# A change to a kernel

A Trainium2 kernel in raw Bass. Each change is traced through the code before it is run; then its result is given, and at the end why.

## The inputs

From the reference program:

~~~python
kernel_name = 'mk_vit_tower_d1_tok_img1024_r4_7b8331'
~~~

The reference program's inputs, by name, type and shape:

~~~text
x: float32 [8, 512, 256, 4]
L0_tok_weight: float32 [256, 4]
L0_tok_weighted_sum: float32 [256, 256]
L0_attn_qkv_w: float32 [768, 256]
L0_attn_qkv_b: float32 [768]
L0_attn_out_w: float32 [256, 256]
L0_attn_out_b: float32 [256]
L0_ffn_Wg: float32 [256, 8]
L0_ffn_bg: float32 [8]
L0_ffn_W1: float32 [8, 256, 1024]
L0_ffn_b1: float32 [8, 1024]
L0_ffn_W2: float32 [8, 1024, 256]
L0_ffn_b2: float32 [8, 256]
~~~

## The kernel

This version passes the check below. Parts that the changes do not touch are left out, as marked.

~~~python
from contextlib import ExitStack
import concourse.bass as bass
from concourse import mybir
F32 = mybir.dt.float32
F32R = mybir.dt.float32r
F16 = mybir.dt.float16
I32 = mybir.dt.int32
ALU = mybir.AluOpType
ACT = mybir.ActivationFunctionType
AX = mybir.AxisListType
P = 128
BATCHES = 8
TOKENS = 512
TT = TOKENS // P
D = 256
DK = D // P
TAPS = 4
XK = D * TAPS // P
HEADS = 16
HD = D // HEADS
GROUPS = HEADS // 4
QKV = 3 * D
EXPERTS = 8
HIDDEN = 1024
HM = HIDDEN // P
CHUNKS = EXPERTS * HM
LAG = 3
HBUFS = 4
UNITS = GROUPS * TT
LN_EPS = 1e-5
NORM_EPS = 1e-12
SCORE_SCALE = HD ** -0.5
ONE_BITS = 127 << 23
EXPONENT = 0x7F800000
RSQRT_GUESS = 0x5F1FFFF9
FIRST_STEP = 0.703952253
FIRST_GAP = 2.38924456
THIRD = 0.375
TOP = 2.0 ** 14
FLOOR = 2.0 ** -40
def attention_order(alone=False, first_ffn=False):
    steps = []
    mix, sooner, att_at = (FIRST_MIX, 1.5, FIRST_ATT) if first_ffn else (MIX, 0.0, range(TT))
    for t in range(TT):
        steps += [(mix[t - 1] - 0.05 if t else 0.3, "split", t), (mix[t], "mix", t),
                  (9.0 - sooner + 1.5 * t, "ln1_turn", t), (10.55 - sooner + 1.5 * t, "qkv", t),
                  (10.6 - sooner + 1.5 * t, "rotate", t),
                  (UNIT[max(t - 1, 0)] + 0.1 * min(t, 1) - 0.6 * sooner, "unit", t),
                  (UNIT[t] + 0.3 - 0.6 * sooner, "stack", t)]
    steps += [(6.8, "ln1", 0), (15.7 - sooner, "qk_norm", 0), (24.0, "out_bias", 0)]
    if alone:
        early = ["mix_weights 0", "split_half 0", "mix_weights 1", "split_half 1", "split 1", "split 2",
                 "projections 0", "mix 0", "split 3", "mix 1", "ln1_half 0", "mix 2", "mix 3", "ln1_turn 0", "ln1_turn 1",
                 "ln1_half 1", "qkv 0", "rotate 0", "ln1_turn 2", "qkv 1", "rotate 1", "ln1_turn 3", "qkv 2",
                 "rotate 2", "qkv 3", "rotate 3", "qk_norm 0", "unit 0", "unit 1", "stack 0", "unit 2", "stack 1",
                 "key_turn 0", "key_copy 0", "unit 3", "stack 2", "key_turn 1", "key_copy 1", "stack 3", "key_turn 2",
                 "key_copy 2", "key_turn 3", "key_copy 3", "projections 1"]
        steps = [(0.1 * k, name.split()[0], int(name.split()[1])) for k, name in enumerate(early)]
        steps.append((30.0, "out_bias", 0))
    first = 25.6
    for n in range(2 * UNITS):
        steps.append((first + PACE * n, "scores", n))
    for u in range(UNITS):
        steps.append((first + PACE * min(2 * u + 3, 2 * UNITS) + 1e-6, "weigh", u))
    for g in range(GROUPS):
        steps += [(first + PACE * (8 * (g + 1) + 1) + 0.15, "out_copy", g),
                  (first + PACE * (8 * (g + 1) + 3) + 0.2, "out_turn", g)]
    tail = first + PACE * (2 * UNITS + 4) + 1
    for t in range(TT):
        steps += [(tail + att_at[t], "att_turn", t), (tail + att_at[t] + 1.1, "project", t), (tail + 7.6 + 0.8 * t, "ln2_turn", t),
                  (tail + 8.5 + 0.8 * t, "logits", t)]
    steps += [(tail + 5.2, "ln2", 0), (tail + 11.2, "gates", 0), (tail + 12.7, "gates_turn", 0),
              (tail + 13.7, "bias2", 0)]
    steps.sort(key=lambda s: s[0])
    return steps
PACE = 0.66
MIX = [2.1, 3.5, 4.9, 6.3]
FIRST_MIX = [3.6, 4.3, 5.2, 6.3]
FIRST_ATT = [0.0, 1.7, 2.5, 3.4]
UNIT = [18.55, 19.4, 20.2, 21.0]
PIECES = 4
def bodies():
    attention = attention_order()
    prep = []
    for e in range(2, EXPERTS):
        start = HM * (e - 1)
        at = {2: (None, -7.5, -4.4, -4.0, 0.2, 0.9, 3.2, 3.9),
              3: (-3.8, -1.0, -0.5, -0.3, 0.3, 1.1, 3.3, 4.1)}.get(e, (0.6, 2.0, 2.8, 3.0, 4.0, 4.8, 5.6, 6.4))
        stages = [("maxima", 2 * e), ("maxima", 2 * e + 1), ("share", e), ("scales", e)]
        stages += [("parts", PIECES * e + p) for p in range(PIECES)]
        prep += [(start + when, *stage) for when, stage in zip(at, stages) if when is not None]
    def merge(waiting, done=0):
        waiting, order = sorted(waiting, key=lambda s: s[0]), []
        for c in range(CHUNKS + LAG):
            if c < CHUNKS:
                if c >= done:
                    order.append(("f1", c))
                while waiting and waiting[0][0] < c + 0.5:
                    order.append(waiting.pop(0)[1:])
            else:
                while waiting:
                    order.append(waiting.pop(0)[1:])
            if c >= LAG:
                order.append(("f2", c - LAG))
                if (c - LAG) % HM == HM - 1:
                    order.append(("acc", (c - LAG) // HM))
            while waiting and waiting[0][0] < c + 1:
                order.append(waiting.pop(0)[1:])
        return order
    between = {("scores", 0): [("maxima", 0), ("maxima", 1), ("reduce", 0), ("scales", 0),
                               ("parts", 0), ("parts", 1), ("parts", 2), ("parts", 3)],
               ("scores", 12): [("maxima", 2), ("maxima", 3), ("reduce", 1), ("scales", 1), ("parts", 4), ("parts", 5)],
               ("scores", 20): [("parts", 6), ("parts", 7)], ("scores", 28): [("maxima", 4)],
               ("scores", 10): [("stack_b2", 0)],
               ("logits", TT - 1): [("f1", 0)],
               ("gates", 0): [("f1", 1), ("f1", 2)],
               ("gates_turn", 0): [("f1", 3)]}
    first = []
    for step in attention_order(alone=True):
        first += [step[1:]] + between.get(step[1:], [])
    return first, merge(attention_order(first_ffn=True) + prep, done=4), merge(attention), merge([])
def exps_first(order):
    order = list(order)
    for k in range(len(order) - 1):
        if order[k][0] == "f1" and order[k + 1][0] in ("scores", "gates"):
            order[k], order[k + 1] = order[k + 1], order[k]
    return order
class Signal:
    def __init__(self, sem, per_batch):
        self.sem, self.per_batch = sem, per_batch
    def at(self, batch, count):
        return batch * self.per_batch + count
def wait(eng, signal, batch, count):
    value = signal.at(batch, count)
    if not (isinstance(value, int) and value <= 0):
        eng.wait_ge(signal.sem, value)
class Chain:
    def __init__(self, sem):
        self.sem, self.count = sem, 0
    def link(self, eng, ins):
        ins.then_inc(self.sem, 1)
        self.count += 1
        eng.wait_ge(self.sem, self.count)
def build(nc, x_t, mix_w, mix_sum_t, qkv_w_t, qkv_b, out_w_t, out_b, gate_w, gate_b, w1, b1_t, w2, b2,
          rope_cos, rope_sin, unit, out):
    first_order, second_order, merged, last_order = bodies()
    w1_parts = nc.dram_tensor("w1_parts", [EXPERTS, P, 2, DK, HIDDEN], F16, kind="Internal").ap()
    w2_parts = nc.dram_tensor("w2_parts", [EXPERTS, P, 2, HM, D], F16, kind="Internal").ap()
    with ExitStack() as ctx:
        def sb(name, shape, dt=F32):
            return ctx.enter_context(nc.sbuf_tensor(name, shape, dt))
        def bank(name):
            return ctx.enter_context(nc.psum_tensor(name, [P, 512], F32))
        def two_banks(name):
            return ctx.enter_context(nc.psum_tensor(name, [P, 2, 512], F32))
        def sem(name):
            return ctx.enter_context(nc.semaphore(name))
        def signal(name, per_batch):
            return Signal(sem(name), per_batch)
        ident = sb("ident", [P, P])
        mix = sb("mix", [P, 2, XK, D], F32R)
        qkvw = sb("qkvw", [P, 2, DK, QKV], F32R)
        outw = sb("outw", [P, 2, DK, D], F32R)
        qkvb = sb("qkvb", [P, QKV])
        outb = sb("outb", [P, D])
        gatew = sb("gatew", [P, DK, EXPERTS])
        gateb = sb("gateb", [P, EXPERTS])
        b2raw = sb("b2raw", [3 * EXPERTS, D])
        b2sb = sb("b2sb", [3 * EXPERTS, D], F32R)
        b2low = sb("b2low", [3 * EXPERTS, 1])
        b1raw = sb("b1raw", [P, EXPERTS, HM])
        b1s = sb("b1s", [P, EXPERTS, HM])
        cos = sb("cos", [P, TT, HD])
        sin = sb("sin", [P, TT, HD])
        unscale = sb("unscale", [P, EXPERTS])
        raw = sb("raw", [P, 4096])
        w1s = [sb(f"w1s{i}", [P, 2, DK, HIDDEN], F16) for i in range(2)]
        w2s = [sb(f"w2s{i}", [P, 2, HM, D], F16) for i in range(2)]
        xraw = [sb(f"xraw{i}", [P, XK, P]) for i in range(2)]
        resid = sb("resid", [P, TT, D])
        normed = sb("normed", [P, TT, D])
        turned_h = sb("turned_h", [P, 2, DK, P], F32R)
        turned_l = sb("turned_l", [P, 2, DK, P], F32R)
        qk = sb("qk", [P, TT, 2 * D])
        tmp_a = sb("tmp_a", [P, 2 * D])
        tmp_b = sb("tmp_b", [P, 2 * D])
        stack = sb("stack", [P, 2, HEADS, 4, HD], F16)
        qt = sb("qt", [P, HEADS // 2, TOKENS], F16)
        kt = sb("kt", [P, HEADS // 2, TOKENS], F16)
        v1 = sb("v1", [P, TT, HEADS, 2, HD])
        probs = [sb(f"probs{i}", [P, 4, TOKENS]) for i in range(2)]
        xh = sb("xh", [P, XK, P], F32R)
        xl = sb("xl", [P, XK, P], F32R)
        spare_w1 = w1s[1][:].rearrange("p a k n -> p (a k n)").bitcast(F32).rearrange("p (i k t) -> p i k t", i=2, t=P)
        odd_x = [[outw[:, i].rearrange("p k n -> p (k n)").rearrange("p (k t) -> p k t", t=P) for i in range(2)],
                 [w[:].rearrange("p i k t -> p (i k) t") for w in (turned_h, turned_l)]]
        units_at = probs[1]
        stacks = [stack, probs[1][:, 2:4, :].rearrange("p j t -> p (j t)").bitcast(F16)
                  .rearrange("p (a h s d) -> p a h s d", a=2, h=HEADS, s=4)]
        more_stacks = w1s[1][:].rearrange("p a k n -> p (a k n)").rearrange("p (i a h s d) -> p i a h s d", i=2, a=2,
                                                                            h=HEADS, s=4)
        squares = [probs[0][:, t, :] for t in range(TT)]
        osb = tmp_b
        att = normed
        stats = sb("stats", [P, TT, 2, 3])
        mean = sb("mean", [P, TT])
        var = sb("var", [P, TT])
        gap = sb("gap", [P, TT])
        ss = sb("ss", [P, TT, 2 * HEADS])
        y1 = sb("y1", [P, TT * 2 * HEADS])
        y2 = sb("y2", [P, TT * 2 * HEADS])
        y3 = sb("y3", [P, TT * 2 * HEADS])
        rc = sb("rc", [P, TT, 4])
        wide = sb("wide", [P, 2, DK, P])
        lg = sb("lg", [P, TT, EXPERTS])
        eg = sb("eg", [P, TT, EXPERTS])
        pg = sb("pg", [P, TT, EXPERTS])
        wg = sb("wg", [P, TT, EXPERTS])
        wg3 = sb("wg3", [P, TT, 3, EXPERTS], F32R)
        turned_gates = sb("turned_gates", [P, TOKENS], F32R)
        wt = turned_gates[0:3 * EXPERTS, :]
        x16s = [sb(f"x16_{i}", [P, 2, DK, TOKENS], F16) for i in range(2)]
        gws = [sb(f"gw{i}", [P, TT, EXPERTS]) for i in range(2)]
        accs = [sb(f"acc{i}", [P, TT, D]) for i in range(2)]
        h32 = [sb(f"h32_{i}", [P, TOKENS]) for i in range(2)]
        hh = [sb(f"hh{i}", [P, TOKENS], F16) for i in range(HBUFS)]
        hl = [sb(f"hl{i}", [P, TOKENS], F16) for i in range(HBUFS)]
        mx = sb("mx", [P, 3])
        mxr = sb("mxr", [P, 3])
        bound = sb("bound", [P, 2])
        pow2 = sb("pow2", [P, 2])
        inv2 = sb("inv2", [P, 2])
        scl = sb("scl", [P, 2])
        both_s = two_banks("bank_s")
        bank_s = [both_s[:, i, :] for i in range(2)]
        bank_m = bank("bank_m")
        bank_o = bank("bank_o")
        both_h = two_banks("bank_h")
        bank_h = [both_h[:, i, :] for i in range(2)]
        bank_f = [bank(f"bank_f{i}") for i in range(2)]
        turn_ps = bank_m[:, :].rearrange("p (k t) -> p k t", t=P)
        tile_ps = [b[:, 0:DK * P].rearrange("p (k t) -> p k t", t=P) for b in (bank_m, bank_o)]
        consts_in = sem("consts_in")
        pool_consts = sem("pool_consts")
        rope_in = sem("rope_in")
        rope_apart = sem("rope_apart")
        qk_apart = sem("qk_apart")
        b2_in = sem("b2_in")
        b2_made = Chain(sem("b2_made"))
        mix_in = [sem(f"mix_in{i}") for i in range(2)]
        proj_in = [sem(f"proj_in{i}") for i in range(2)]
        mix_made = [sem(f"mix_made{i}") for i in range(2)]
        set_hi = sem("set_hi")
        set_lo = sem("set_lo")
        raw_in = [sem(f"raw_in{i}") for i in range(2)]
        maxima = sem("maxima")
        maxima_all = sem("maxima_all")
        maxima_summed = sem("maxima_summed")
        scales = sem("scales")
        scale_v = Chain(sem("scale_v"))
        parts_hi = sem("parts_hi")
        parts_lo = sem("parts_lo")
        parts_out = [sem(f"parts_out{i}") for i in range(2)]
        w1_in = [signal(f"w1_in{i}", 16 * EXPERTS // 2) for i in range(2)]
        w2_in = [signal(f"w2_in{i}", 16 * EXPERTS // 2) for i in range(2)]
        x_in = [signal(f"x_in{i}", 16 * TT // 2) for i in range(2)]
        x_first = [sem(f"x_first{i}") for i in range(2)]
        x_hi = signal("x_hi", 2 * TT)
        x_lo = signal("x_lo", 2 * TT)
        x_used = signal("x_used", 2 * TT)
        mixed_out = signal("mixed_out", TT)
        resid_out = signal("resid_out", TT)
        ln1_out = signal("ln1_out", TT)
        ln1_turned = signal("ln1_turned", TT)
        ln1_hi = signal("ln1_hi", TT)
        ln1_lo = signal("ln1_lo", TT)
        resid_biased = signal("resid_biased", 1)
        qkv_done = signal("qkv_done", TT)
        qkv_out = signal("qkv_out", TT)
        v_out = signal("v_out", TT)
        v_biased = sem("v_biased")
        squared = signal("squared", TT)
        summed = signal("summed", TT)
        qk_unit = signal("qk_unit", TT)
        stack_hi = signal("stack_hi", 2 * TT)
        stack_ready = signal("stack_ready", 2 * TT)
        keys_turned = sem("keys_turned")
        stack_turned = [signal(f"stack_turned{a}", 16 * TT) for a in range(2)]
        scored = signal("scored", 4 * UNITS)
        exped = signal("exped", 2 * UNITS)
        weighed = signal("weighed", UNITS)
        o_out = signal("o_out", GROUPS)
        o_turned = signal("o_turned", GROUPS)
        att_out = signal("att_out", GROUPS)
        att_turned = signal("att_turned", TT)
        att_hi = signal("att_hi", TT)
        att_lo = signal("att_lo", TT)
        projected = signal("projected", TT)
        h2_out = signal("h2_out", TT)
        ln2_out = signal("ln2_out", TT)
        ln2_turned = signal("ln2_turned", TT)
        ln2_wide = signal("ln2_wide", 2 * TT)
        ln2_lo = signal("ln2_lo", TT)
        gated = signal("gated", TT)
        logit = signal("logit", 1)
        gexp = signal("gexp", 1)
        gweight = signal("gweight", 1)
        gturned = signal("gturned", 1)
        gt_out = signal("gt_out", 1)
        b2_done = signal("b2_done", 2)
        att_v = Chain(sem("att_v"))
        accn_ready = signal("accn_ready", 2)
        z_ready = signal("z_ready", CHUNKS)
        h_hi = signal("h_hi", 2 * CHUNKS)
        h_lo = signal("h_lo", CHUNKS)
        f2_done = signal("f2_done", CHUNKS)
        f2_half = signal("f2_half", EXPERTS)
        acc_done = signal("acc_done", EXPERTS * TT)
        stored = signal("stored", 32)
        block = ctx.enter_context(nc.Block())
        def sums_bank(e):
            return (bank_o if e == EXPERTS - 1 else bank_m)[:, 0:3]
        def x_rows(b, t):
            return spare_w1[:, t - 2] if b == 0 and t >= 2 else xraw[t % 2]
        def x_parts(b, t, half):
            return odd_x[half] if b == 0 and t % 2 else (xh[:, half_x[half]], xl[:, half_x[half]])
        def x_landed(eng, b, t):
            if b == 0 and t >= 2:
                eng.wait_ge(x_first[t - 2], 16)
            else:
                wait(eng, x_in[t % 2], b, 16 * (t // 2 + 1) - (16 if b else 0))
        def x_free(eng, b, t, half):
            back = 2 if b == 0 else 1
            if t >= back or b:
                wait(eng, x_used, b, 2 * (t - back) + half + 1)
        def score_banks(n, alone):
            return both_h if alone and n % 2 else both_s
        def qkv_banks(t, alone):
            return bank_h if alone and t % 2 else bank_s
        def key_bank(t):
            return bank_f[t % 2][:, :].bitcast(F16).rearrange("p (h t) -> p h t", t=P)
        def stack_of(b, t):
            return more_stacks[:, t - 2] if b == 0 and t >= 2 else stacks[t % 2]
        def stack_slots(b, t, a):
            stack_t = stack_of(b, t)
            high, low = ((stack_t[:, 0, :, 0:4:2, :], stack_t[:, 0, :, 1:4:2, :]) if a == 0 else
                         (stack_t[:, 1, :, 0:2, :], stack_t[:, 1, :, 2:4, :]))
            values = units_at[:, t % 2, a * D:(a + 1) * D].rearrange("p (h d) -> p h d", d=HD)
            return high, low, values.unsqueeze(2).broadcast_to([P, HEADS, 2, HD])
        def piece(p, part):
            half, quarter = divmod(p % PIECES, PIECES // 2)
            w = (w2s if half else w1s)[p // PIECES % 2]
            cut = slice(1024 * quarter, 1024 * (quarter + 1))
            return (w[:, part].rearrange("p k n -> p (k n)")[:, cut],
                    raw[:, 2048 * half:2048 * (half + 1)][:, cut], scl[:, half:half + 1])
        def run(eng, steps):
            def ordered(steps_):
                return exps_first(steps_) if eng is nc.scalar else steps_
            for stage, n in ordered(first_order):
                steps(stage, n, 0 if stage == "f1" else None, 0)
            for stage, n in ordered(second_order):
                steps(stage, n, 0, 1)
            for i in range(1, BATCHES - 1):
                for stage, n in ordered(merged):
                    steps(stage, n, i, i + 1)
            for stage, n in last_order:
                steps(stage, n, BATCHES - 1, None)
        taps = raw[:, 0:TAPS * D].rearrange("p (t o) -> p t o", t=TAPS)
        sums = raw[:, TAPS * D:(TAPS + DK) * D].rearrange("p (k o) -> p k o", k=DK)
        spare_w2 = w2s[1][:].rearrange("p a k n -> p (a k n)").bitcast(F32)
        raw_qkv = spare_w2[:, 0:DK * QKV]
        raw_out = spare_w2[:, DK * QKV:DK * (QKV + D)]
        made = probs[0][:].rearrange("p j t -> p (j t)")
        half_x = [slice(XK // 2 * i, XK // 2 * (i + 1)) for i in range(2)]
        half_mix = [slice(XK // 2 * D * i, XK // 2 * D * (i + 1)) for i in range(2)]
        flat_mix = [mix[:, part].rearrange("p k o -> p (k o)") for part in range(2)]
        apart = raw_qkv.rearrange("p (k n) -> p k n", k=DK)
        raw_bias = tmp_a[:, 0:2 * D]
        raw_cos, raw_sin = (tmp_b[:, i * TT * HD:(i + 1) * TT * HD] for i in range(2))
        def split_pairs(eng, out_ap, in_ap):
            return eng.tensor_copy(out_ap.rearrange("p (h s f) -> p h s f", s=2, f=HD // 2),
                                   in_ap.rearrange("p (h f s) -> p h s f", s=2, f=HD // 2))
        def make_mix(eng, half):
            rows = made.rearrange("p (k o) -> p k o", o=D)
            eng.wait_ge(mix_in[0], 32)
            if half:
                eng.wait_ge(mix_in[1], 16)
            for k in range(XK)[half_x[half]]:
                ins = eng.tensor_tensor(rows[:, k, :], sums[:, k % DK, :], taps[:, k // DK, :], ALU.mult)
            ins.then_inc(mix_made[half], 1)
        @block.sync
        def _(sp):
            def load_x(b, tiles):
                for t in tiles:
                    if b:
                        wait(sp, x_lo, b, 2 * (t - 1))
                        wait(sp, x_hi, b, 2 * (t - 1))
                    sp.dma_start(x_rows(b, t)[:], x_t[b * TT + t])\
                        .then_inc(x_first[t - 2] if b == 0 and t >= 2 else x_in[t % 2].sem, 16)
            sp.dma_start(sums, mix_sum_t.rearrange("(k p) o -> p k o", p=P)).then_inc(mix_in[0], 16)
            sp.dma_start(taps[:, 0:TAPS // 2], mix_w[0:TAPS // 2].partition_broadcast(P)).then_inc(mix_in[0], 16)
            load_x(0, [0])
            sp.dma_start(taps[:, TAPS // 2:TAPS], mix_w[TAPS // 2:TAPS].partition_broadcast(P))\
              .then_inc(mix_in[1], 16)
            load_x(0, [1, 2, 3])
            sp.dma_start(raw_qkv.rearrange("p (k n) -> p k n", k=DK),
                         qkv_w_t.rearrange("(k p) n -> p k n", p=P)).then_inc(proj_in[0], 16)
            sp.dma_start(raw_out.rearrange("p (k n) -> p k n", k=DK),
                         out_w_t.rearrange("(k p) n -> p k n", p=P)).then_inc(proj_in[1], 16)
            for dst, src in ((raw_bias, qkv_b[0:2 * D].partition_broadcast(P)),
                             (raw_cos, rope_cos.rearrange("p t d -> p (t d)")),
                             (raw_sin, rope_sin.rearrange("p t d -> p (t d)"))):
                sp.dma_start(dst, src).then_inc(rope_in, 16)
            for dst, src in ((ident, unit), (qkvb[:, 2 * D:QKV], qkv_b[2 * D:QKV].partition_broadcast(P)),
                             (outb, out_b.partition_broadcast(P)), (gatew, gate_w.rearrange("(k p) e -> p k e", p=P)),
                             (gateb, gate_b.partition_broadcast(P)), (b1raw, b1_t)):
                sp.dma_start(dst[:], src).then_inc(consts_in, 16)
            for part in range(3):
                sp.dma_start(b2raw[part * EXPERTS:(part + 1) * EXPERTS], b2).then_inc(b2_in, 16)
            def load_raw_w1(e):
                if e:
                    sp.wait_ge(parts_lo, PIECES * (e - 1) + PIECES // 2)
                else:
                    sp.wait_ge(set_lo, 2)
                sp.dma_start(raw[:, 0:2048].rearrange("p (k n) -> p k n", k=DK),
                             w1[e].rearrange("(k p) n -> p k n", p=P)).then_inc(raw_in[0], 16)
            def load_raw_w2(e):
                if e:
                    sp.wait_ge(parts_lo, PIECES * e)
                sp.dma_start(raw[:, 2048:4096].rearrange("p (k n) -> p k n", k=HM),
                             w2[e].rearrange("(k p) n -> p k n", p=P)).then_inc(raw_in[1], 16)
            def load_raw(e):
                load_raw_w1(e)
                load_raw_w2(e)
            def store_parts(e):
                sp.wait_ge(parts_hi, PIECES * (e + 1))
                sp.wait_ge(parts_lo, PIECES * (e + 1))
                sp.dma_start(w1_parts[e], w1s[e % 2][:]).then_inc(parts_out[e % 2], 16)
                sp.dma_start(w2_parts[e], w2s[e % 2][:]).then_inc(parts_out[e % 2], 16)
            def load_expert(b, e):
                s = e % 2
                wait(sp, z_ready, b, HM * (e - 1))
                sp.dma_start(w1s[s][:], w1_parts[e]).then_inc(w1_in[s].sem, 16)
                wait(sp, f2_done, b, HM * (e - 1))
                sp.dma_start(w2s[s][:], w2_parts[e]).then_inc(w2_in[s].sem, 16)
            def turn_stacks(b, tiles):
                for t in tiles:
                    for a in range(2 if b else 1):
                        wait(sp, stack_ready, b, 2 * t + a + 1)
                        if t == 0:
                            wait(sp, scored, b, 0)
                        else:
                            wait(sp, stack_turned[a], b, 16 * t)
                        sp.dma_start_transpose((qt, kt)[a][:, :, t * P:(t + 1) * P],
                                               stack_of(b, t)[:, a].rearrange("p h s d -> p (h s d)"))\
                          .then_inc(stack_turned[a].sem, 16)
            def store(b):
                for half in range(2):
                    tiles = slice(TT // 2 * half, TT // 2 * (half + 1))
                    wait(sp, acc_done, b, EXPERTS * TT - TT // 2 * (1 - half))
                    sp.dma_start(out[b].rearrange("(t p) d -> p t d", p=P)[:, tiles], accs[b % 2][:, tiles])\
                      .then_inc(stored.sem, 16)
            load_raw_w2(0)
            load_raw_w1(0)
            load_x(1, [0, 1])
            turn_stacks(0, range(TT))
            load_raw(1)
            store_parts(0)
            load_raw(2)
            store_parts(1)
            load_x(1, [2, 3])
            for e in range(2, EXPERTS):
                if e + 1 < EXPERTS:
                    load_raw_w1(e + 1)
                if e == 3:
                    turn_stacks(1, range(TT))
                if e + 1 < EXPERTS:
                    load_raw_w2(e + 1)
                store_parts(e)
            for done in parts_out:
                sp.wait_ge(done, 32 * EXPERTS // 2)
            load_x(2, [0, 1])
            load_expert(1, 0)
            load_expert(1, 1)
            store(0)
            def body(b, more, far):
                if more:
                    load_x(b + 1, [2, 3])
                for e in range(2, EXPERTS):
                    load_expert(b, e)
                    if more and e == 3:
                        turn_stacks(b + 1, range(TT))
                if far:
                    load_x(b + 2, [0, 1])
                if more:
                    load_expert(b + 1, 0)
                    load_expert(b + 1, 1)
                store(b)
            for i in range(1, BATCHES - 2):
                body(i, True, True)
            body(BATCHES - 2, True, False)
            body(BATCHES - 1, False, False)
            sp.wait_ge(stored.sem, 32 * BATCHES)
        @block.gpsimd
        def _(pool):
            def steps(stage, n, fb, ab):
                if stage == "f1":
                    wait(pool, h_hi, fb, 2 * (n + 1))
                    wait(pool, f2_done, fb, n - HBUFS + 1)
                    pool.tensor_tensor(hl[n % HBUFS][:], h32[n % 2][:], hh[n % HBUFS][:], ALU.subtract)\
                        .then_inc(h_lo.sem, 1)
                elif stage == "projections" and n == 1:
                    for t in range(TT):
                        wait(pool, v_out, ab, t + 1)
                        pool.tensor_tensor(v1[:, t, :, 0, :], v1[:, t, :, 0, :],
                                           qkvb[:, 2 * D:QKV].rearrange("p (h d) -> p h d", d=HD), ALU.add)\
                            .then_inc(v_biased, 1)
                elif stage == "reduce":
                    pool.wait_ge(maxima, 3 * (n + 1))
                    if n:
                        pool.wait_ge(scales, n)
                    pool.partition_all_reduce(mxr[:], mx[:], P, bass.bass_isa.ReduceOp.max).then_inc(maxima_all, 1)
                elif stage == "out_bias":
                    wait(pool, ln1_out, ab, TT)
                    if fb is None:
                        wait(pool, scored, ab, 2)
                    pool.tensor_tensor(resid[:], resid[:], outb[:].unsqueeze(1).broadcast_to([P, TT, D]),
                                       ALU.add).then_inc(resid_biased.sem, 1)
            pool.memset(v1[:, :, :, 1, :], 1.0).then_inc(pool_consts, 1)
            pool.wait_ge(proj_in[0], 16)
            for k in range(DK):
                ins = split_pairs(pool, qk[:, k, :], apart[:, k, 0:2 * D])
            ins.then_inc(qk_apart, 1)
            pool.wait_ge(rope_in, 16 * 3)
            split_pairs(pool, qkvb[:, 0:2 * D], raw_bias)
            for dst, src in ((cos, raw_cos), (sin, raw_sin)):
                ins = split_pairs(pool, dst[:].rearrange("p t d -> p (t d)"), src)
            ins.then_inc(rope_apart, 1)
            pool.wait_ge(consts_in, 16 * 6)
            pool.tensor_copy(hl[0][:, 0:P], ident[:]).then_inc(pool_consts, 1)
            run(pool, steps)
        @block.scalar
        def _(act):
            def copy(out_ap, in_ap):
                return act.activation(out_ap, in_ap, ACT.Copy)
            def split_x(b, t, halves):
                x_landed(act, b, t)
                for half in halves:
                    x_free(act, b, t, half)
                    copy(x_parts(b, t, half)[0], x_rows(b, t)[:, half_x[half]]).then_inc(x_hi.sem, 1)
            def steps(stage, n, fb, ab):
                if stage == "split":
                    split_x(ab, n, range(2))
                elif stage == "split_half":
                    split_x(ab, 0, [n])
                elif stage == "mix_weights":
                    act.wait_ge(mix_made[n], 1)
                    copy(flat_mix[0][:, half_mix[n]], made[:, half_mix[n]]).then_inc(set_hi, 1)
                elif stage == "projections":
                    act.wait_ge(proj_in[n], 16)
                    if n == 0:
                        copy(qkvw[:, 0, :, 2 * D:QKV], apart[:, :, 2 * D:QKV])
                        act.wait_ge(qk_apart, 1)
                        copy(qkvw[:, 0, :, 0:2 * D], qk[:, 0:DK, :]).then_inc(set_hi, 1)
                    else:
                        copy(outw[:, 0].rearrange("p k n -> p (k n)"), raw_out).then_inc(set_hi, 1)
                elif stage == "mix" and fb is None:
                    wait(act, x_used, ab, 2 * (n + 1))
                    copy(resid[:, n, :], bank_s[n % 2][:, 0:D]).then_inc(resid_out.sem, 1)
                elif stage == "qkv" and fb is None:
                    wait(act, qkv_done, ab, n + 1)
                    if n == 0:
                        act.wait_ge(pool_consts, 1)
                    copy(v1[:, n, :, 0, :],
                         qkv_banks(n, True)[1][:, 0:D].rearrange("p (h d) -> p h d", d=HD)).then_inc(v_out.sem, 1)
                elif stage == "ln1_turn":
                    wait(act, ln1_turned, ab, n + 1)
                    if n >= 2:
                        wait(act, qkv_done, ab, n - 1)
                    wait(act, projected, ab, 0)
                    copy(turned_h[:, n % 2], tile_ps[n % 2]).then_inc(ln1_hi.sem, 1)
                elif stage == "rotate":
                    wait(act, qkv_out, ab, n + 1)
                    wait(act, weighed, ab, 0)
                    act.activation(squares[n], qk[:, n, :], ACT.Square).then_inc(squared.sem, 1)
                elif stage == "stack":
                    wait(act, qk_unit, ab, n + 1)
                    for a in range(2):
                        wait(act, weighed, ab, 0)
                        if n >= 2 and ab:
                            wait(act, stack_turned[a], ab, 16 * (n - 1))
                        high, _, unit_qk = stack_slots(ab, n, a)
                        copy(high, unit_qk).then_inc(stack_hi.sem, 1)
                elif stage == "key_copy":
                    act.wait_ge(keys_turned, n + 1)
                    copy(kt[:, :, n * P:(n + 1) * P], key_bank(n)).then_inc(stack_turned[1].sem, 16)
                elif stage == "scores":
                    u, half = divmod(n, 2)
                    if half == 0:
                        wait(act, weighed, ab, u - 1)
                    wait(act, scored, ab, 2 * n + 2)
                    act.activation(probs[u % 2][:, 2 * half:2 * half + 2, :], score_banks(n, fb is None)[:, :, :], ACT.Exp,
                                   scale=SCORE_SCALE).then_inc(exped.sem, 1)
                elif stage == "out_copy":
                    wait(act, weighed, ab, 4 * (n + 1))
                    wait(act, o_turned, ab, n)
                    copy(osb[:], bank_o[:, :]).then_inc(o_out.sem, 1)
                elif stage == "att_turn":
                    wait(act, att_turned, ab, n + 1)
                    if n >= 2:
                        wait(act, projected, ab, n - 1)
                    wait(act, qkv_done, ab, TT)
                    copy(turned_h[:, n % 2], tile_ps[n % 2]).then_inc(att_hi.sem, 1)
                elif stage == "ln2_turn":
                    wait(act, ln2_turned, ab, n + 1)
                    if n >= 2:
                        wait(act, gated, ab, n - 1)
                        wait(act, ln2_lo, ab, n - 1)
                    copy(wide[:, n % 2], tile_ps[n % 2]).then_inc(ln2_wide.sem, 1)
                    wait(act, z_ready, ab - 1, 0)
                    copy(x16s[ab % 2][:, 0, :, n * P:(n + 1) * P], tile_ps[n % 2]).then_inc(ln2_wide.sem, 1)
                elif stage == "gates":
                    wait(act, logit, ab, 1)
                    act.activation(eg[:], lg[:], ACT.Exp, scale=-1.0).then_inc(gexp.sem, 1)
                elif stage == "gates_turn":
                    wait(act, gturned, ab, 1)
                    wait(act, b2_done, ab, 0)
                    copy(wt, bank_m[0:3 * EXPERTS, :]).then_inc(gt_out.sem, 1)
                elif stage == "f1":
                    e, m = divmod(n, HM)
                    wait(act, z_ready, fb, n + 1)
                    wait(act, h_lo, fb, n - 1)
                    act.activation(h32[n % 2][:], bank_h[n % 2][:, :], ACT.Relu,
                                   bias=b1s[:, e, m:m + 1]).then_inc(h_hi.sem, 1)
                    wait(act, f2_done, fb, n - HBUFS + 1)
                    act.activation(hh[n % HBUFS][:], bank_h[n % 2][:, :], ACT.Relu,
                                   bias=b1s[:, e, m:m + 1]).then_inc(h_hi.sem, 1)
                elif stage == "parts" and n >= 2 * PIECES:
                    e, p = divmod(n, PIECES)
                    act.wait_ge(scales, e + 1)
                    if e >= 2 and p == 0:
                        act.wait_ge(parts_out[e % 2], 32 * (e // 2))
                        wait(act, z_ready, 0, HM * (e - 1))
                    if e >= 2 and p == PIECES // 2:
                        wait(act, f2_done, 0, HM * (e - 1))
                    high, cut, scale = piece(n, 0)
                    act.activation(high, cut, ACT.Copy, scale=scale).then_inc(parts_hi, 1)
            run(act, steps)
        @block.tensor
        def _(pe):
            def parts(out_ap, high, low, w, lo_w, start=True, stop=True):
                n = len(high)
                for k in range(n):
                    pe.matmul(out_ap, high[k], w[k], start=start and k == 0, stop=False, skip_group_check=True)
                    pe.matmul(out_ap, high[k], lo_w[k], start=False, stop=False, skip_group_check=True)
                    last = pe.matmul(out_ap, low[k], w[k], start=False, stop=stop and k == n - 1,
                                     skip_group_check=True)
                return last
            def turn(signal_, t, source):
                for k in range(DK):
                    last = pe.transpose(tile_ps[t % 2][:, k, :], source(k), ident[:])
                last.then_inc(signal_.sem, 1)
            def steps(stage, n, fb, ab):
                if stage == "mix":
# ... lines 665 to 668 left out
                    for half in range(2):
# ... lines 670 to 674 left out
                        high, low = x_parts(ab, n, half)
                        last = parts(bank_s[n % 2][:, 0:D], [high[:, k % (XK // 2), :] for k in ks], [low[:, k % (XK // 2), :] for k in ks],
                                     [mix[:, 0, k, :] for k in ks], [mix[:, 1, k, :] for k in ks],
                                     start=half == 0, stop=half == 1)
# ... lines 679 to 692 left out
                elif stage == "qkv":
# ... lines 694 to 707 left out
                    low = [turned_l[:, n % 2, k, :] for k in range(DK)]
                    parts(at_qk[:, :], high, low, [qkvw[:, 0, k, 0:2 * D] for k in range(DK)],
                          [qkvw[:, 1, k, 0:2 * D] for k in range(DK)])
                    last = parts(at_v[:, 0:D], high, low, [qkvw[:, 0, k, 2 * D:QKV] for k in range(DK)],
                                 [qkvw[:, 1, k, 2 * D:QKV] for k in range(DK)])
                    last.then_inc(qkv_done.sem, 1)
                elif stage == "key_turn":
# ... lines 715 to 723 left out
                    last.then_inc(keys_turned, 1)
                elif stage == "scores":
                    (g, tile), half = divmod(n // 2, TT), n % 2
                    if n == 0:
# ... lines 728 to 772 left out
                elif stage == "project":
# ... lines 774 to 777 left out
                    if n == 0 and fb is None:
                        pe.wait_ge(set_lo, 4)
                    last = parts(bank_s[n % 2][:, 0:D], [turned_h[:, n % 2, k, :] for k in range(DK)],
                                 [turned_l[:, n % 2, k, :] for k in range(DK)], [outw[:, 0, k, :] for k in range(DK)],
                                 [outw[:, 1, k, :] for k in range(DK)])
# ... lines 783 to 818 left out
                elif stage == "bias2":
                    wait(pe, gt_out, ab, 1)
                    wait(pe, h2_out, ab, TT)
                    for t in range(TT):
                        last = pe.matmul(bank_s[t // 2][:, t % 2 * D:(t % 2 + 1) * D], wt[:, t * P:(t + 1) * P],
                                         b2sb[:, :], start=True, stop=True, skip_group_check=True)
                        if t % 2:
                            last.then_inc(b2_done.sem, 1)
                elif stage == "f1":
                    e, m = divmod(n, HM)
                    if n == 0:
# ... lines 830 to 865 left out
        def _(dve):
# ... lines 867 to 879 left out
            def norm_scale(tiles):
                st, g, m, v = stats[:, tiles], gap[:, tiles], mean[:, tiles], var[:, tiles]
                dve.tensor_tensor(g, st[:, :, 0, 1], st[:, :, 1, 1], ALU.subtract)
                dve.tensor_tensor(m, st[:, :, 0, 1], st[:, :, 1, 1], ALU.add)
                att_v.link(dve, dve.tensor_tensor(v, st[:, :, 0, 2], st[:, :, 1, 2], ALU.add))
                dve.tensor_scalar(m, m, 0.5, None, ALU.mult)
                dve.tensor_scalar(v, v, 1.0 / D, LN_EPS, ALU.mult, ALU.add)
                att_v.link(dve, dve.scalar_tensor_tensor(g, g, 0.25, g, ALU.mult, ALU.mult))
                att_v.link(dve, dve.tensor_tensor(v, v, g, ALU.add))
                rsqrt(v, tiles)
            def split_x(b, t, halves):
                x_landed(dve, b, t)
                for half in halves:
                    high, low = x_parts(b, t, half)
                    wait(dve, x_hi, b, 2 * t + half + 1)
                    x_free(dve, b, t, half)
                    dve.tensor_tensor(low, x_rows(b, t)[:, half_x[half]], high.bitcast(F32), ALU.subtract)\
                        .then_inc(x_lo.sem, 1)
            def steps(stage, n, fb, ab):
# ... lines 899 to 1037 left out
                elif stage == "ln2_turn":
# ... lines 1039 to 1041 left out
                    dve.tensor_tensor(x16[:, 1, :, cut], wide[:, n % 2], x16[:, 0, :, cut], ALU.subtract)\
                       .then_inc(ln2_lo.sem, 1)
                elif stage == "gates":
                    wait(dve, gated, ab, TT)
                    dve.tensor_tensor(lg[:], bank_s[0][:, 0:TT * EXPERTS].rearrange("p (t e) -> p t e", t=TT),
# ... lines 1047 to 1098 left out
                elif stage == "stack_b2":
                    stack_b2()
                elif stage == "parts":
                    high, _, _ = piece(n, 0)
                    low, cut, scale = piece(n, 1)
# ... lines 1104 to 1107 left out
            def stack_b2():
                dve.wait_ge(b2_in, 16 * 3)
                dve.wait_ge(consts_in, 16 * 6)
                b2_made.link(dve, dve.tensor_copy(b2sb[:], b2raw[:]))
                dve.tensor_reduce(b2low[:], ident[0:3 * EXPERTS, 2 * EXPERTS:3 * EXPERTS], AX.X, ALU.add)
                b2_made.link(dve, dve.scalar_tensor_tensor(b2raw[:], b2sb[:].bitcast(F32), -2.0, b2raw[:],
                                                           ALU.mult, ALU.add))
                b2_made.link(dve, dve.scalar_tensor_tensor(b2sb[:], b2raw[:], b2low[:], b2sb[:].bitcast(F32),
                                                           ALU.mult, ALU.add))
# ... lines 1117 to 1137 left out
_OUTS = [((8, 512, 256), "float32")]
def _rope_tables(np):
    pos = np.arange(TOKENS, dtype=np.float32)
    half = HD // 2
    inv = (np.float32(1.0) / np.power(np.float32(2500), np.arange(half, dtype=np.float32) / np.float32(half)))
    theta = (pos[:, None] * inv.astype(np.float32)[None, :]).astype(np.float32)
    s, c = np.sin(theta), np.cos(theta)
    cos = np.repeat(c, 2, axis=1)
    sin = np.stack([-s, s], axis=-1).reshape(TOKENS, HD)
    return [np.ascontiguousarray(a.reshape(TT, P, HD).transpose(1, 0, 2)).astype(np.float32) for a in (cos, sin)]
def kernel(**inputs):
# ... lines 1149 to 1175 left out
    for name, a in laid.items():
        a = _np.ascontiguousarray(a)
        arrays[f"in_{name}_dram"] = a
        args.append(nc.dram_tensor(f"in_{name}_dram", a.shape, _mybir.dt.from_np(a.dtype), kind="ExternalInput").ap())
    for n, (shape, dtype) in enumerate(_OUTS):
        dt = _mybir.dt.from_np(_np.dtype(dtype))
        args.append(nc.dram_tensor(f"out_{n}_dram", shape, dt, kind="ExternalOutput").ap())
    build(nc, *args)
    r = _run(nc, [arrays], core_ids=[0])
    got = tuple(r.results[0][f"out_{n}_dram"] for n in range(len(_OUTS)))
    return got[0]
~~~

## The check

Each version is built for the chip and then run in the instruction-level simulator with its race detector on. The run must end, and the outputs must be finite and agree with the reference within bounds. A version can fail by a data race, a semaphore race, a deadlock, NaN or inf, wrong values, a read of memory that it has not written, or a refusal by the build. The simulator fills memory that was never written with NaN and refuses most reads of bytes that still belong to an earlier tile.

## Change 1, to the kernel above

~~~diff
--- before.py
+++ after.py
@@ -84,8 +84,8 @@
     prep = []
     for e in range(2, EXPERTS):
         start = HM * (e - 1)
-        at = {2: (None, -7.5, -4.4, -4.0, 0.2, 0.9, 3.2, 3.9),
-              3: (-3.8, -1.0, -0.5, -0.3, 0.3, 1.1, 3.3, 4.1)}.get(e, (0.6, 2.0, 2.8, 3.0, 4.0, 4.8, 5.6, 6.4))
+        at = {2: (None, -7.5, -2.4, -1.7, 0.2, 0.9, 3.2, 3.9),
+              3: (-3.8, -1.0, 0.8, 1.2, 4.7, 5.3, 5.9, 6.5)}.get(e, (0.6, 2.0, 3.2, 3.5, 4.3, 5.0, 5.7, 6.4))
         stages = [("maxima", 2 * e), ("maxima", 2 * e + 1), ("share", e), ("scales", e)]
         stages += [("parts", PIECES * e + p) for p in range(PIECES)]
         prep += [(start + when, *stage) for when, stage in zip(at, stages) if when is not None]
@@ -121,9 +121,10 @@
     return first, merge(attention_order(first_ffn=True) + prep, done=4), merge(attention), merge([])
 def exps_first(order):
     order = list(order)
-    for k in range(len(order) - 1):
-        if order[k][0] == "f1" and order[k + 1][0] in ("scores", "gates"):
-            order[k], order[k + 1] = order[k + 1], order[k]
+    for passed, step in (("parts", ("scores",)), ("f1", ("scores", "gates"))):
+        for k in range(len(order) - 1):
+            if order[k][0] == passed and order[k + 1][0] in step:
+                order[k], order[k + 1] = order[k + 1], order[k]
     return order
 class Signal:
     def __init__(self, sem, per_batch):
@@ -470,12 +471,10 @@
             store_parts(1)
             load_x(1, [2, 3])
             for e in range(2, EXPERTS):
-                if e + 1 < EXPERTS:
-                    load_raw_w1(e + 1)
                 if e == 3:
                     turn_stacks(1, range(TT))
                 if e + 1 < EXPERTS:
-                    load_raw_w2(e + 1)
+                    load_raw(e + 1)
                 store_parts(e)
             for done in parts_out:
                 sp.wait_ge(done, 32 * EXPERTS // 2)
~~~

### Trace

**Step 1, the hunks.**
- Hunk 1: the `at` times in `bodies()` for experts 2, 3 and the default. These move `share`, `scales` and `parts` within `second_order` only. Touched, among others: `raw`, `mx`, `scl`, `sums_bank` (`bank_m`, or `bank_o` for expert 7), `w1s`, `w2s`, and semaphores `parts_hi`, `parts_lo`, `scales`, `maxima_summed`.
- Hunk 2: `exps_first` also lets `scores` pass `parts`, on ScalarE only.
- Hunk 3: on the SP queue, `load_raw_w1(e + 1)` moves behind `turn_stacks(1, ...)`, joined with `load_raw_w2(e + 1)`. It matters only at e = 3; at other e the order is the old one.

**Step 2, the new times in numbers.** `start = HM * (e - 1)`.
- Expert 2 (start 8): maxima 5 at 0.5, share 5.6, scales 6.3, parts 8..11 at 8.2, 8.9, 11.2, 11.9.
- Expert 3 (start 16): maxima 12.2 and 15.0, share 16.8, scales 17.2, parts 12..15 at 20.7, 21.3, 21.9, 22.5.
- Expert 4 (start 24): maxima 24.6 and 26.0, share 27.2, scales 27.5, parts 28.3, 29.0, 29.7, 30.4.
- Expert 7 (start 48): share 51.2, scales 51.5, parts 52.3 to 54.4.

Each expert's first two parts must precede its first `f1`, which comes at c = 8e. The last parts are at 11.9 against 16, 22.5 against 24, 30.4 against 32 and 54.4 against 56. All precede.

**Step 3, is there a cycle through the SP queue at e = 2 and 3?**
The SP order is `load_raw(3)`, `store_parts(2)`, `turn_stacks(1)`, `load_raw(4)`, `store_parts(3)`.
- `load_raw_w1(3)` waits `parts_lo` 4*2+2 = 10, given by part 9 at 8.9. `load_raw_w2(3)` and the store wait for 12, at 11.9.
- Maxima 6 at 12.2 and 7 at 15.0 lie after both, so VectorE does not block in front of the part that releases its own load.
- `turn_stacks` for tile t waits `stack_ready`; stacks stand at `UNIT[t] + 0.3 - 0.9`: 17.95, 18.8, 19.6, 20.4. ScalarE at stack 2 does `wait(act, stack_turned[a], ab, 16 * (n - 1))`, which needs tile 0 transposed. SP is then already inside `turn_stacks`, since everything before it needs nothing later than 11.9.

With the old SP order and the new times, `load_raw_w1(4)` would have waited for `parts_lo` 14, at 21.3, in front of the transposes, while stack 2 at 19.6 needs a transpose. Hunk 3 removes exactly that cycle.

**Step 4, what hangs behind the transposes now?**
`load_raw_w1(4)` follows stack 3 (20.4) and waits for 14 (21.3). `load_raw_w2(4)` waits for 16 (22.5). Their first readers are maxima 8 at 24.6 and maxima 9 at 26.0, later on every engine's list. `("scores", 0)` at 25.6 needs the transposes, issued by 20.4. The `scored` wait at (1, 0) is 64, all of batch 0, finished in `first_order`. No cycle remains here.

For e = 4 the SP does `load_raw(5)` with waits 18 and 20, at 29.0 and 30.4; maxima 10 comes at 32.6. The last is e = 6: `load_raw(7)` waits 26 and 28, at 45.0 and 46.4, against maxima at 48.6. These close.

**Step 5, are the weight buffers free when parts overwrite them?**
ScalarE at p = 0 waits `parts_out[e % 2]` for `32 * (e // 2)` and `z_ready` for `HM * (e - 1)`; at p = 2 it waits `f2_done` for the same count.
- Expert 2: `z_ready` 8 is f1 chunk 7, before 8.2. `f2_done` 8 is f2 chunk 7, emitted at c = 10, before 11.2.
- Expert 3: `parts_out[1]` 32 is `store_parts(1)`, issued before the loop. `f2_done` 16 comes at c = 18, before 21.9.
- Expert 4: 64 on `parts_out[0]` are stores 0 and 2; store 4 cannot be issued until `parts_lo` reaches 20, so the wait cannot be met by wrong increments.
- Expert 5: 64 on `parts_out[1]` needs store 3, which waits for 16, at 22.5.

All are explicit waits, so the move changes timing but not the protection.

**Step 6, does `raw` stay safe?**
`load_raw_w1(e)` still waits `parts_lo` at `PIECES * (e - 1) + PIECES // 2`, and `load_raw_w2(e)` at `PIECES * e`. The VectorE body of `parts` is partly left out, so its wait on `parts_hi` is not seen. The function bodies of the loads are unchanged.

**Step 7, does a moved `share` land on a PSUM bank in use?**
`share` is left out, and so is the guard of the next writer; what can be compared is the order against other users of `bank_m` and `bank_o`.
- Expert 2: from 3.6/4.0 to 5.6/6.3. Users nearby: mixes 1 to 3 are on `bank_s`; `ln1_turn 0` on `bank_m` comes at 7.5, after `ln1` at 6.8, which VectorE runs after scales 2.
- Expert 3: from 15.5/15.7 to 16.8/17.2. The last `ln1_turn` is at 12.0, qkv 3 at 13.55; the next `out_turn` is at 33.06. Nothing is crossed.
- Expert 5: 35.2/35.5, between `out_turn` at 33.06 and 38.34, as before.
- Expert 6: 43.2/43.5, with `out_turn 2` at 25.6 + 0.66*27 + 0.2 = 43.62. Close, yet scales still precede it in every list.
- Expert 7 on `bank_o`: 51.2/51.5. `out_copy 3` is at 47.53, `att_turn 0` (`bank_m`) at 50.36, `att_turn 1` (`bank_o`) at 52.06.

`project 0` at 51.46 now falls between share 7 and scales 7. It uses `bank_s[0]`, and TensorE has issued share 7 before it, so VectorE's wait for `projected` does not depend on scales 7.

The relative order of share, scales and the users of the bank that each share writes is therefore the old one. The explicit guards themselves are not visible.

**Step 8, can the `exps_first` change deadlock or reorder data?**
The first pass carries `parts` forward over neighbouring `scores`. Then `[f1, parts, scores]` becomes `[f1, scores, parts]`, and the second pass makes it `[scores, f1, parts]`.

ScalarE's exp waits `scored`; TensorE reaches those scores after f1 of the same chunk and earlier steps only. An intervening f2 or other step breaks adjacency. VectorE may stand at `parts` for `parts_hi`, but nothing lies between `parts` and `scores` in the list, so TensorE needs no later VectorE step to reach the scores.

The order of parts among themselves, and of exps, is kept, so the cumulative counts `parts_hi`, `exped` and `h_hi` keep their meaning. In `first_order` parts 0..7 are skipped on ScalarE by `n >= 2 * PIECES`. `merged` and `last_order` hold no parts.

**Step 9, is `scl` overwritten early?**
Scales 3 at 17.2 follow part 11 at 11.9, and scales 4 at 27.5 follow part 15 at 22.5. The distance remains several chunks in VectorE order. `make_scales` is left out.

**Step 10, weighing.** No operand, shape or allocation changes. The riskiest piece is the SP order around `turn_stacks(1, range(TT))`; it is closed by `load_raw(e + 1)` now standing behind it, with maxima 8 at 24.6 after part 15 at 22.5. The remaining doubt is the unseen guard on `bank_m` and `bank_o` after `share`. The forecast is a pass.

Verdict before the run: it passes the check (chance of passing: 86 in 100).

### Result

The version passed the check. It also gave the right result on a Trainium2 chip.

## Why change 1 passed

A near version deadlocked:

~~~text
DeadlockException: Deadlock detected!
simulate(): machine quiescent with 41 timeline(s) still parked — deadlock:
  core 0 I-124: parked on SemWait { wait: SyncWait { sync_type: semaphore, id: 123, ant_name: Some("parts_lo"), wait_mode: sem_ge_imm, wait_value: Some(14), wait_reg: None }, receive_overhead_ns: 0 }
  core 0 I-21851: parked on SemWait { wait: SyncWait { sync_type: semaphore, id: 151, ant_name: Some("stack_hi"), wait_mode: sem_ge_imm, wait_value: Some(13), wait_reg: None }, receive_overhead_ns: 11 }
[cut]
~~~

From that version to this one:

~~~diff
--- before.py
+++ after.py
@@ -86,5 +86,5 @@
         start = HM * (e - 1)
         at = {2: (None, -7.5, -2.4, -1.7, 0.2, 0.9, 3.2, 3.9),
-              3: (-3.8, -1.0, 0.8, 1.2, 4.7, 5.3, 5.9, 6.5)}.get(e, (0.6, 2.0, 3.6, 3.8, 4.4, 5.1, 5.8, 6.5))
+              3: (-3.8, -1.0, 0.8, 1.2, 4.7, 5.3, 5.9, 6.5)}.get(e, (0.6, 2.0, 3.2, 3.5, 4.3, 5.0, 5.7, 6.4))
         stages = [("maxima", 2 * e), ("maxima", 2 * e + 1), ("share", e), ("scales", e)]
         stages += [("parts", PIECES * e + p) for p in range(PIECES)]
@@ -472,10 +472,8 @@
             load_x(1, [2, 3])
             for e in range(2, EXPERTS):
-                if e + 1 < EXPERTS:
-                    load_raw_w1(e + 1)
                 if e == 3:
                     turn_stacks(1, range(TT))
                 if e + 1 < EXPERTS:
-                    load_raw_w2(e + 1)
+                    load_raw(e + 1)
                 store_parts(e)
             for done in parts_out:
~~~

The risky place is the SP queue at e = 3. Change 1 moves expert 3's parts 12 and 13 from 16.3 and 17.1 to 20.7 and 21.3, behind stack 2 at 19.6. `load_raw_w1(4)` waits for `parts_lo` 4*3 + 2 = 14, which part 13 gives.

The near version keeps that load in front of `turn_stacks(1, range(TT))`. Its message shows `parts_lo` parked at 14, and `stack_hi` parked at 13 = 8 + 5, the first half of stack 2 in batch 1. From the code, ScalarE is likely held there by `wait(act, stack_turned[a], ab, 16 * (n - 1))`, which needs tile 0 transposed. SP is parked before the transposes, and VectorE cannot reach part 13 until stack 2 is done. That is a cycle.

This version calls `load_raw(e + 1)` after the transposes, so everything SP waits for ahead of them is given by 11.9. In the kernel before the change, part 13 at 17.1 came before the first stack at 17.95, so the old SP order was safe. The delayed load is still early enough: its waits are met at 21.3 and 22.5, and maxima 8 comes at 24.6.

The deciding rule comes from the code: SP issues in program order, so a wait holds every later transfer.

The trace in hindsight. The forecast was right. Step 3 decided it: it named the cycle that the old SP order would make with the new times, and the near version's message shows its count of 14 on `parts_lo`, and a wait on `stack_hi` for the stack 2 that it named. Step 4 closed the other side, the later load against maxima 8.

Steps 6, 7 and 9 rested partly on left-out lines: the VectorE wait on `parts_hi`, the guards on `bank_m` and `bank_o` after `share`, and `make_scales`. The pass settles, for the simulated run, that no race was flagged there; the right result on the chip was a separate run.

To carry over. When steps are delayed in a shared order, find each queue wait that the delayed step releases, and check whether work queued behind that wait is needed by a step that now comes before it.
